# A change to a kernel

A Trainium2 kernel in raw Bass. Each change is traced through the code before it is run; then its result is given, and at the end why.

## The inputs

From the reference program:

~~~python
kernel_name = 'mk_gnn_resnorm_d2_gnn_r8_f81ab7'
~~~

The reference program's inputs, by name, type and shape:

~~~text
x: float32 [6250, 256]
src: int32 [106250]
dst: int32 [106250]
edge_weight: float32 [106250]
edge_weight_n2: float32 [106250]
L0_gnn_batch_ptr: int32 [65]
L0_gnn_W_rel: float32 [256, 256]
L0_gnn_b_rel: float32 [256]
L0_gnn_W_root: float32 [256, 256]
L0_gnn_ln1_w: float32 [256]
L0_gnn_ln1_b: float32 [256]
L0_gnn_W1: float32 [256, 256]
L0_gnn_b1: float32 [256]
L0_gnn_ln2_w: float32 [256]
L0_gnn_ln2_b: float32 [256]
L0_gnn_W2: float32 [256, 256]
L0_gnn_b2: float32 [256]
L1_gnn_gamma: float32 [256]
L1_gnn_beta: float32 [256]
L1_gnn_W_in: float32 [256, 256]
L1_gnn_b_in: float32 [256]
L1_gnn_W_out: float32 [256, 256]
L1_gnn_b_out: float32 [256]
L1_gnn_W_x2i: float32 [512, 512]
L1_gnn_b_x2i: float32 [512]
L1_gnn_W_h2h: float32 [256, 512]
~~~

## The kernel

This version passes the check below. Parts that the changes do not touch are left out, as marked.

~~~python
import concourse.bass as bass
from concourse import mybir
from contextlib import ExitStack
F32 = mybir.dt.float32
I32 = mybir.dt.int32
ALU = mybir.AluOpType
ACT = mybir.ActivationFunctionType
AX = mybir.AxisListType
ENG = mybir.EngineType
N = 6250
E = 106250
D = 256
P = 128
EPS = 1e-5
NB = -(-N // P)
NP = NB * P
LAST = N - (NB - 1) * P
UN = 8
NC = -(-E // (P * 2 * UN)) * 2 * UN
NS = -(-(NC + NB - 1) // (2 * UN)) * 2 * UN
IT = NS // (2 * UN)
TJ = -(-(NS + 12) // P)
TW = TJ * P
# ... lines 24 to 31 stand in the diff
    ctx = ExitStack()
    with ctx:
        def sb(name, shape, dt=F32):
            return ctx.enter_context(nc.sbuf_tensor(name, shape, dt))
        sems = []
        def sem(name):
            s = ctx.enter_context(nc.semaphore(name))
            sems.append(s)
            return s
        y_dram = nc.dram_tensor("y_nodes", (NP, D), F32, kind="Internal").ap()
        part_dram = nc.dram_tensor("gate_parts", (NP, 2 * D), F32, kind="Internal").ap()
        list_dram = {k: nc.dram_tensor(f"{k}_list", (P * NS, F), I32, kind="Internal").ap() for k in ("dst", "src")}
# ... lines 44 to 62 stand in the diff
        blk_i = sb("blk_i", [P, BW], I32)
        blk_f = sb("blk_f", [P, BW])
        blk_n = sb("blk_n", [P, BW])
        t_i = sb("t_i", [P, TJ], I32)
        t_f = sb("t_f", [P, TJ])
        ones = sb("ones", [P, P])
        ident = sb("ident", [P, P])
        ltri = sb("ltri", [P, P])
        cnt = sb("cnt", [P, BW])
        off = {k: sb(f"off_{k}", [P, BW]) for k in ("dst", "src")}
        tw = sb("tw", [P, 12, BW])
        twi = sb("twi", [P, BW], I32)
        ge = sb("ge", [P, TJ, NB - 1])
        bad = sb("bad", [P, 1])
        flag = sb("flag", [P, 1])
        flag_i = sb("flag_i", [P, 1], I32)
# ... lines 79 to 82 left out
        b1row = acc_a[:, 20 * D:21 * D]
        st_row = sb("st_row", [P, 2, D])
        gb = sb("gb", [P, 2, KT])
        stc = sb("stc", [P, 2, KT])
        bio = sb("bio", [P, 2, KT])
        brl = sb("brl", [P, KT])
# ... lines 89 to 95 stand in the diff
        stats = sb("stats", [P, KT, NB, 6])
        fst = sb("fst", [P, KT, 2])
        epsc = sb("epsc", [P, 1])
        mhalf = sb("mhalf", [P, 1])
        st6 = sb("st6", [P, 6, 6])
        mv = sb("mv", [P, 6, 2])
        rsd = sb("rsd", [P, 12])
        wk = acc_b[:, :]
        src_i = wk[:, 0:NC].bitcast(I32)
        dst_i = wk[:, NC:2 * NC].bitcast(I32)
        dnx_i = wk[:, 2 * NC:3 * NC].bitcast(I32)
        w_f = wk[:, 3 * NC:4 * NC]
        w2_f = wk[:, 4 * NC:5 * NC]
        src_rec = wk[:, 5 * NC:8 * NC].bitcast(I32).rearrange("p (c f) -> p c f", f=F)
        blk = {"dst": wk[:, 8 * NC:9 * NC], "src": wk[:, 9 * NC:10 * NC]}
# ... lines 111 to 116 stand in the diff
        wx = raw[:, 5 * 512:9 * 512].rearrange("p (t n) -> p t n", t=2 * KT)
# ... lines 118 to 134 stand in the diff
        s_wt = sem("weights_loaded")
        s_io = sem("iotas_made")
        s_cst = sem("constants_made")
        s_dve = sem("vector_chain")
        s_dead = sem("dead_lists_written")
        s_cnt = sem("counts_ready")
        s_tot = sem("totals_ready")
        s_tr = sem("tables_to_transpose")
        s_trd = sem("tables_transposed")
# ... lines 144 to 149 stand in the diff
        s_stg = {k: sem(f"{k}_scatter_staged") for k in ("dst", "src")}
        s_sct = {k: [sem(f"{k}_scattered{h}") for h in range(2)] for k in ("dst", "src")}
        s_rel = {k: sem(f"{k}_list_loaded") for k in ("dst", "src")}
        s_fw = sem("fused_weights_in_psum")
# ... lines 154 to 165 stand in the diff
        s_ve = sem("variance_shifted")
        d = {n: sem(n) for n in (
            "xs_loaded0", "xs_loaded1", "agg_scaled", "agg_transposed", "aggT_copied", "z1_ready", "z1_stats",
            "z1_std", "z1_norm", "r1_relu", "r1_transposed", "rT_copied", "z2_ready", "z2_stats", "z2_std",
            "o_stats", "o_std", "y_ready", "y_stored0", "y_stored1", "y_transposed", "y_statted", "rc_ready",
# ... lines 171 to 179 left out
        def wait_apart(eng, s, val):
            eng.wait_ge(s, val)
            eng.sem_inc(s_apart[eng.engine], 1)
        def tiles(eng, body):
            body(0)
# ... lines 185 to 195 stand in the diff
            sp.dma_start(xs[:, 0, :], a["x"][0:P, :]).then_inc(d["xs_loaded0"], 16)
            sp.dma_start(xT[:, 0, :].rearrange("p (t n) -> p t n", t=KT), a["xT"][:, :, 0:P]).then_inc(d["xs_loaded0"], 16)
        def tile_loads_r(sp, t, h):
            sp.wait_ge(d["o_stats"], t - 1)
            sp.dma_start(xs[:, h, :], a["x"][bass.ds(t * P, P), :]).then_inc(d[f"xs_loaded{h}"], 16)
            sp.dma_start(xT[:, h, :].rearrange("p (t n) -> p t n", t=KT),
                         a["xT"][:, :, bass.ds(t * P, P)]).then_inc(d[f"xs_loaded{h}"], 16)
        def y_store(sp, t, h):
            sp.wait_ge(d["y_ready"], t + 1)
            sp.dma_start(y_dram[bass.ds(t * P, P), :], yo[:, h, :]).then_inc(d[f"y_stored{h}"], 16)
        def p_load(sp, t):
            sp.dma_start(p_y, y_dram[bass.ds(t * P, P), :]).then_inc(d["p_y_loaded"], 16)
        def p_store(sp, t):
            sp.wait_ge(d["p_out_ready"], t + 2)
            sp.dma_start(part_dram[bass.ds(t * P, P), :], p_out).then_inc(d["p_out_stored"], 16)
            sp.wait_ge(d["p_out_stored"], 16 * t + 16)
            sp.sem_inc(d["p_out_free"], 1)
        def f_load(sp, t, q):
            sp.dma_start(yt[:, q, :], y_dram[bass.ds(t * P, P), :]).then_inc(d[f"f_loaded{q}"], 16)
            sp.dma_start(part[:, q, :], part_dram[bass.ds(t * P, P), :]).then_inc(d[f"f_loaded{q}"], 16)
        def out_store(sp, t, h):
            sp.wait_ge(d["f_out"], t + 1)
            sp.dma_start(out[bass.ds(t * P, P), :], fo[:, h, :]).then_inc(d[f"out_stored{h}"], 16)
        @block.sync
        def _(sp):
            for t, v in ((dst_i, a["dst_pc"]), (dnx_i, a["dnx_pc"]), (src_i, a["src_pc"]), (w_f, a["w_pc"]), (w2_f, a["w2_pc"])):
                sp.dma_start(t, v).then_inc(s_in, 16)
# ... lines 223 to 234 stand in the diff
                reload_list(sp, "dst")
            tile_loads(sp, 0)
            def pair(i):
                for h in (1, 0):
                    t = 2 * i + (2 - h)
                    tile_loads_r(sp, t, h)
# ... lines 241 to 250 stand in the diff
                p_load(sp, t + 1)
                p_store(sp, t)
            p_store(sp, NB - 1)
            sp.wait_ge(s_add, C_ADD + 3 * NS)
            for t in range(4):
# ... lines 256 to 263 left out
            with sp.Fori(0, (NB - 1) // 4 - 1) as i:
# ... lines 265 to 270 left out
        def scatter_pool(pool, k):
            src = lists()[k][0]
            pool.wait_ge(s_dead, 32)
            pool.wait_ge(s_pos[k], 1)
            def body(i):
                for h in range(2):
                    c = 2 * UN * i + UN * h
                    ge_(pool, s_sct[k][h], 16 * UN * i)
                    nc.gpsimd.tensor_copy(sc_s[:, h, :, :], src[:, bass.ds(c, UN), :]).then_inc(s_stg[k], 1)
                    nc.gpsimd.tensor_copy(pos_s[:, h, :], pos_i[:, bass.ds(c, UN)]).then_inc(s_stg[k], 1)
                    wait_apart(pool, s_stg[k], 4 * i + 2 * h + 2)
                    for j in range(UN):
                        nc.gpsimd.indirect_dma_start(
                            out=list_dram[k], out_offset=bass.IndirectOffsetOnAxis(ap=pos_s[:, h, j:j + 1], axis=0),
                            in_=sc_s[:, h, j, :], in_offset=None).then_inc(s_sct[k][h], 16)
            body(0)
            with pool.Fori(1, NC // (2 * UN)) as i:
                body(i)
        def gather_pool(pool, table, phase):
# ... lines 290 to 296 stand in the diff
                            in_offset=bass.IndirectOffsetOnAxis(ap=rec_s[:, h, j, 0:1], axis=0),
                        ).then_inc(s_gat[UN * h + j], 16)
        @block.gpsimd
        def _(pool):
# ... lines 301 to 312 stand in the diff
            nc.gpsimd.affine_select(out=ident[:, :], in_=ident[:, :], compare_op=ALU.not_equal, fill=1.0, base=0,
# ... lines 314 to 320 stand in the diff
            nc.gpsimd.memset(one3[0:1, :], 0.0)
            nc.gpsimd.memset(epsc[:, :], EPS)
            nc.gpsimd.memset(mhalf[:, :], -0.5).then_inc(s_cst, 1)
            pool.wait_ge(s_flag, 1)
            uns = pool.value_load(flag_i[0:1, 0:1], min_val=0, max_val=1)
            with pool.If(uns > 0):
                scatter_pool(pool, "dst")
            gather_pool(pool, a["x"], 0)
            scatter_pool(pool, "src")
# ... lines 330 to 334 left out
            def h_tile(t, q):
                pool.wait_ge(d[f"f_loaded{q}"], 8 * (t - q) + 32)
                nc.gpsimd.tensor_tensor(hh[:, q, :], yt[:, q, :], st_row[:, 0, :], ALU.mult).then_inc(s_hm, 1)
                pool.wait_ge(s_hm, t + 1)
                nc.gpsimd.tensor_tensor(hh[:, q, :], hh[:, q, :], st_row[:, 1, :], ALU.add).then_inc(d["h_ready"], 1)
            def rstd(t, h):
                pool.wait_ge(d["f_stats"], t + 3)
                nc.gpsimd.tensor_tensor(rsd[:, 4 + h:5 + h], mv[:, h, 1:2], epsc[:, :], ALU.add).then_inc(s_ve, 1)
# ... lines 343 to 353 left out
            with pool.Fori(0, (NB - 1) // 4 - 1) as i:
# ... lines 355 to 357 left out
        def scale_act(act, phase, first=0, end=IT, extra=None):
            with act.Fori(first, end) as i:
                for s in range(2 * UN):
                    t = 2 * UN * i + s
                    act.wait_ge(s_gat[s], 16 * (IT * phase) + 16 * i + 16)
                    act.wait_ge(s_mm, phase * NS + t + 1)
                    nc.scalar.activation(msg[:, s % RING, 0:D + 1], g_row[:, s, :], ACT.Copy,
                                         scale=rec_s[:, s // UN, s % UN, 2:3].bitcast(F32)).then_inc(s_msg, 1)
                    if extra is not None:
                        extra(i, s)
        @block.scalar
        def _(act):
            raw_loads = [
# ... lines 371 to 379 left out
                (gb[:, 0, :], a["gamma"]), (gb[:, 1, :], a["beta"]), (bx[0:1, :], a["b_x2i"]),
# ... lines 381 to 386 left out
            def a_tile(t, h):
                act.wait_ge(d["rc_ready"], t + 1)
                act.wait_ge(d["agg_transposed"], t + 1)
                nc.scalar.activation(aggS[:, h, :], acc_a[:, bass.ds(t * AW, D)], ACT.Copy,
                                     scale=rsd[:, h:h + 1]).then_inc(d["agg_scaled"], 1)
                act.wait_ge(d["agg_transposed"], t + 3)
# ... lines 393 to 412 left out
            b_tile(NB - 1, 0)
            act.wait_ge(d["bn_stats_ready"], 1)
            nc.scalar.activation(rsd[:, 8:8 + KT], fst[:, :, 1], ACT.Sqrt, bias=epsc[:, 0:1]).then_inc(d["bn_std"], 1)
            act.wait_ge(s_gdt, 1)
# ... lines 417 to 423 stand in the diff
                if s == 6:
                    act.wait_ge(d["p_transposed"], t + 2)
                    act.wait_ge(d["p_product"], t + 1)
                    nc.scalar.copy(p_yT, ps[4][:, 0:D])
# ... lines 428 to 433 left out
            scale_act(act, 2, NB, IT)
            def s_tile(t, h):
                ge_(act, d["f_transposed"], t - 1)
                nc.scalar.copy(s2S[:, h, :], acc_b[:, bass.ds(t * AW, D)]).then_inc(d["s2_staged"], 1)
# ... lines 438 to 446 left out
            act.wait_ge(s_add, C_ADD + 3 * NS)
# ... lines 448 to 458 left out
            with act.Fori(1, (NB - 1) // 2 - 1) as i:
                pair(i)
            pair((NB - 1) // 2 - 1)
            g_tile(NB - 1, 0)
        def steps_pe(pe, phase, first=0, end=IT, extra=None):
# ... lines 464 to 473 stand in the diff
        @block.tensor
        def _(pe):
            pe.wait_ge(s_cst, 1)
            def totals(n):
                pe.wait_ge(s_cnt, n + 1)
                nc.tensor.matmul(ps[6][:, 0:BW], ones[:, :], cnt[:, :], start=True, stop=True)
                nc.tensor.matmul(ps[6][:, 64:64 + BW], ltri[:, :], cnt[:, :], start=True, stop=True).then_inc(s_tot, 1)
                if n == 0:
                    pe.wait_ge(s_flt, 1)
# ... lines 483 to 488 stand in the diff
            for lhs, k0 in ((wrel, 0), (wroot, 1)):
                for m in range(KT):
                    for k in range(KT):
                        last = nc.tensor.matmul(ps[k0][:, m * D:(m + 1) * D], lhs[:, k, m * P:(m + 1) * P], w1T[:, k, :],
                                                start=(k == 0), stop=(k == KT - 1))
                last.then_inc(s_fw, 1)
            for k in range(KT):
                last = nc.tensor.matmul(ps[2][:, 0:D], brb[:, k, :], w1T[:, k, :], start=(k == 0), stop=(k == KT - 1))
            last.then_inc(s_fw, 1)
            n = 1
            for q, lhs in enumerate((winT, woutT)):
                for m in range(KT):
# ... lines 501 to 503 left out
                    for k in range(KT):
                        last = nc.tensor.matmul(ps[bank][:, :], lhs[:, k, m * P:(m + 1) * P], wx[:, q * KT + k, :],
                                                start=(k == 0), stop=(k == KT - 1))
                    last.then_inc(s_fw, 1)
# ... lines 508 to 510 left out
            nc.tensor.matmul(ps[5][0:3, :], one3[0:1, :], bx[0:1, :], start=False, stop=True).then_inc(s_fw, 1)
# ... lines 512 to 514 left out
            def a_tile(t, h):
                pe.wait_ge(d["agg_scaled"], t + 1)
                pe.wait_ge(d["aggT_copied"], t + 1)
                for k in range(KT):
                    last = nc.tensor.transpose(ps[0][:, k * P:(k + 1) * P], aggS[:, h, k * P:(k + 1) * P], ident[:, :])
                last.then_inc(d["agg_transposed"], 1)
# ... lines 521 to 525 left out
                for k in range(KT):
                    last = nc.tensor.matmul(ps[1][:, 0:D], aggT[:, h, k * P:(k + 1) * P], wP[:, k, :], start=False, stop=(k == KT - 1))
                last.then_inc(d["z1_ready"], 1)
            def b_tile(t, h):
                pe.wait_ge(d["r1_relu"], t + 1)
                pe.wait_ge(d["rT_copied"], t)
                for k in range(KT):
                    last = nc.tensor.transpose(ps[2][:, k * P:(k + 1) * P], u1[:, h, k * P:(k + 1) * P], ident[:, :])
                last.then_inc(d["r1_transposed"], 1)
                pe.wait_ge(d["rT_copied"], t + 1)
                pe.wait_ge(d["z2_stats"], t)
                for k in range(KT):
                    last = nc.tensor.matmul(ps[3][:, 0:D], rT[:, h, k * P:(k + 1) * P], w2T[:, k, :], start=(k == 0), stop=(k == KT - 1))
                last.then_inc(d["z2_ready"], 1)
                pe.wait_ge(d["y_ready"], t + 1)
                pe.wait_ge(d["y_statted"], t)
                for k in range(KT):
                    last = nc.tensor.transpose(ps[4][:, k * P:(k + 1) * P], yo[:, h, k * P:(k + 1) * P], ident[:, :])
                last.then_inc(d["y_transposed"], 1)
# ... lines 545 to 552 left out
            for q in range(2):
                for k in range(KT):
                    last = nc.tensor.matmul(ps[5][:, q * D + k * P:q * D + (k + 1) * P], spread[q][:, k, :], ident[:, :],
                                            start=True, stop=True)
            n = 0
            for q, wt in enumerate((b1w, b2w, wh)):
                for k in range(KT):
                    last = nc.tensor.matmul(ps[6][0:3, :], sel3[:, 2 + q, k, :], wt[:, k, :], start=(n == 0), stop=(n == 3 * KT - 1))
                    n += 1
            last.then_inc(d["bn_rows_in_psum"], 1)
            pe.wait_ge(s_gdt, 1)
            steps_pe(pe, 1)
            def p_pe(t, s):
                if s == 4:
# ... lines 567 to 569 left out
                    for q, v in enumerate((p_y, p_s1)):
                        for k in range(KT):
                            last = nc.tensor.transpose(ps[4][:, (q * KT + k) * P:(q * KT + k + 1) * P],
                                                       v[:, k * P:(k + 1) * P], ident[:, :])
                    last.then_inc(d["p_transposed"], 1)
                for n, (lhs, wt, k) in enumerate([(l, w, k) for l, w in ((p_yT, wh), (p_s1T, b1w)) for k in range(KT)]):
                    if s == 8 + n:
# ... lines 577 to 579 left out
                        last = nc.tensor.matmul(ps[5][:, :], lhs[:, k * P:(k + 1) * P], wt[:, k, :],
                                                start=(n == 0), stop=(n == 2 * KT - 1))
                        if n == 2 * KT - 1:
                            last.then_inc(d["p_product"], 1)
            steps_pe(pe, 2, 0, NB, p_pe)
            steps_pe(pe, 2, NB, IT)
            def c_tile(t, h):
# ... lines 587 to 590 left out
                for k in range(KT):
                    nc.tensor.transpose(ps[h][:, k * P:(k + 1) * P], s2S[:, h, k * P:(k + 1) * P], ident[:, :])
                nc.tensor.transpose(ps[6 + h][0:3, 0:P], rs3s[:, h, :], ident[:, :]).then_inc(d["f_transposed"], 1)
            def m_tile(t, h, q):
                pe.wait_ge(d[f"f_loaded{q}"], 8 * (t - q) + 32)
                pe.wait_ge(d["gates_ready"], t + 1)
                nc.tensor.matmul(ps[2 + h][:, :], ident[:, :], part[:, q, :], start=True, stop=False)
# ... lines 598 to 608 left out
            with pe.Fori(1, (NB - 1) // 4) as i:
# ... lines 610 to 612 left out
        def _(dve):
            v = nc.vector
            chain = [0, 0]
            def link(ins, apart=False):
                chain[0] += 1
                ins.then_inc(s_dve, 1)
                if apart:
                    wait_apart(dve, s_dve, chain[1] + chain[0])
                else:
                    dve.wait_ge(s_dve, chain[1] + chain[0])
            class looped:
                def __init__(self, n, per):
                    self.n, self.per = n, per
                def start(self, i):
                    self.at = chain[0]
                    chain[1] = i * self.per
                def end(self):
# ... lines 630 to 636 stand in the diff
                dve.sem_inc(s, c)
            dve.wait_ge(s_cst, 1)
            v.tensor_copy(node_f[:, :], node_i[:, :])
            v.tensor_copy(blk_f[:, :], blk_i[:, :])
            v.tensor_copy(t_f[:, :], t_i[:, :])
            v.memset(cnt[:, :], 0.0)
            v.memset(off["dst"][:, :], 0.0)
            v.memset(off["src"][:, :], 0.0)
            v.memset(stp[:, :], 0.0)
            v.memset(tw[:, :, :], 0.0)
            v.memset(rank_p, 0.0)
            link(v.memset(one3[0:1, 2:3], 1.0))
            link(v.tensor_scalar(blk_n[:, :], blk_f[:, :], float(P), None, ALU.mult))
            dve.wait_ge(s_in, 80)
# ... lines 651 to 657 stand in the diff
            def counts(k):
                lp = looped(NB, 1)
                with dve.Fori(0, NB) as b:
                    lp.start(b)
                    link(v.tensor_scalar(mask, blk[k], blk_f[:, bass.ds(b, 1)], None, ALU.is_equal, ALU.add,
                                         accum_out=cnt[:, bass.ds(b, 1)]))
                    lp.end()
# ... lines 665 to 668 left out
            def step_tables(k, n):
                T = lambda q: tw[:, q, :]
                tot, nsA, ns, inc, first, D_, E_, fc, lc, tmp = (T(q) for q in range(10))
                link(v.tensor_copy(tot, ps[6][:, 0:BW]))
                link(v.tensor_scalar(tmp, tot, 127.0, None, ALU.add))
                shifted(nsA, tmp)
                if k == "dst":
                    link(v.tensor_tensor_scan(E_, tot, tot, 0.0, ALU.add, ALU.max))
# ... lines 677 to 682 left out
                    link(v.scalar_tensor_tensor(ns, ns, 1.0, tmp, ALU.add, ALU.mult))
                    link(v.tensor_tensor(tmp, nsA, ns, ALU.subtract))
                    link(v.scalar_tensor_tensor(ns, tmp, flag[:, 0:1], ns, ALU.mult, ALU.add))
                else:
                    link(v.tensor_copy(ns, nsA))
                link(v.tensor_tensor_scan(inc, ns, ns, 0.0, ALU.add, ALU.max))
                link(v.tensor_tensor(first, inc, ns, ALU.subtract))
                link(v.scalar_tensor_tensor(off[k][:, 0:BW], first, float(P), ps[6][:, 64:64 + BW], ALU.mult, ALU.add))
                gt = ge[:, :, :]
                link(v.tensor_tensor(gt, t_f[:, :].unsqueeze(2).broadcast_to((P, TJ, NB - 1)),
                                     inc[:, 0:NB - 1].unsqueeze(1).broadcast_to((P, TJ, NB - 1)), ALU.is_ge))
                link(v.tensor_reduce(stp[:, TJ:2 * TJ], gt, AX.X, ALU.add))
                if k == "dst":
                    link(v.tensor_tensor(D_, fc, first, ALU.subtract))
                    link(v.scalar_tensor_tensor(tmp, D_, flag[:, 0:1], D_, ALU.mult, ALU.subtract))
                    link(v.tensor_tensor(lc[:, 0:NB - 1], tmp[:, 0:NB - 1], tmp[:, 1:NB], ALU.subtract))
                    link(v.tensor_tensor(gt, gt, lc[:, 0:NB - 1].unsqueeze(1).broadcast_to((P, TJ, NB - 1)), ALU.mult))
                    link(v.tensor_reduce(stp[:, 0:TJ], gt, AX.X, ALU.add))
                    link(v.tensor_tensor(stp[:, 0:TJ], stp[:, 0:TJ], t_f[:, :], ALU.add))
# ... lines 702 to 714 stand in the diff
                link(v.copy_predicated(rank_p, mask.bitcast(I32), scan))
            def positions(k):
                link(v.tensor_scalar(scan, rank_p, 1.0, None, ALU.subtract))
                link(v.tensor_copy(shr, scan))
                mi = mask.bitcast(I32)
                link(v.tensor_single_scalar(mi, shr, P - 1, ALU.bitwise_and))
                link(v.tensor_single_scalar(shr, shr, 7, ALU.arith_shift_right))
                link(v.scalar_tensor_tensor(pos_i, mi, float(NS), shr, ALU.mult, ALU.add))
                dve.sem_inc(s_pos[k], 1)
            records("dst", dst_i, src_i, w_f)
# ... lines 725 to 727 left out
            counts("dst")
# ... lines 729 to 732 left out
            step_tables("dst", 0)
            records("src", src_i, dst_i, w2_f)
            dve.wait_ge(s_wt, 16 * 20)
            for k in range(KT):
                v.tensor_scalar(brb[:, k, :], ones[:, :], brl[:, k:k + 1], None, ALU.mult)
# ... lines 738 to 744 left out
            v.tensor_tensor(cb[:, :], ps[2][:, 0:D], b1row, ALU.add).then_inc(s_fwc, 1)
# ... lines 746 to 750 left out
            v.memset(acc_a[:, :], 0.0).then_inc(s_az, 1)
            counts("src")
            dve.sem_inc(s_cnt, 1)
            dve.wait_ge(s_tot, 3)
            step_tables("src", 1)
# ... lines 756 to 758 left out
            with dve.If(uns > 0):
                lp = looped(NB, 3)
                with dve.Fori(0, NB) as b:
                    lp.start(b)
                    rank_block("dst", b)
                    lp.end()
                positions("dst")
                dve.wait_ge(s_rel["dst"], 16)
                used = chain[0] - keep
            with dve.If(uns < 1):
                dve.sem_inc(s_dve, used)
            dve.wait_ge(s_dve, chain[0])
            def load_table(k, at, top):
# ... lines 772 to 820 stand in the diff
                link(v.scalar_tensor_tensor(z, z, mv[:, q, 0:1], w, ALU.subtract, ALU.mult))
                return v.scalar_tensor_tensor(o, z, rsd[:, rs:rs + 1], b, ALU.mult, ALU.add)
            def count_tile(t, h):
                ge_(dve, d["agg_scaled"], t)
                link(v.tensor_scalar(rsd[:, h:h + 1], acc_a[:, bass.ds(t * AW + D + 1, 1)], 1.0, None, ALU.max))
                v.reciprocal(rsd[:, h:h + 1], rsd[:, h:h + 1]).then_inc(d["rc_ready"], 1)
            def a_tile(t, h):
                count_tile(t, h)
                dve.wait_ge(d["z1_ready"], t + 3)
                link(v.tensor_tensor(zs1, ps[1][:, 0:D], cb[:, :], ALU.add))
# ... lines 831 to 835 left out
            def b_tile(t, h):
                dve.wait_ge(d["z2_ready"], t + 3)
                link(v.tensor_tensor(zs2, ps[3][:, 0:D], rows[:, 4, :], ALU.add))
# ... lines 839 to 842 left out
                link(v.scalar_tensor_tensor(zs2, zs2, 0.0, xs[:, h, :], ALU.max, ALU.add))
# ... lines 844 to 848 left out
                v.tensor_scalar(yo[:, h, :], zs2, mv[:, 4 + h, 0:1], rsd[:, 6 + h:7 + h], ALU.subtract, ALU.mult).then_inc(d["y_ready"], 1)
            def y_stats(t, last):
                dve.wait_ge(d["y_transposed"], t + 1)
                m = LAST if last else P
                for k in range(KT):
                    ins = v.bn_stats(stats[:, k, bass.ds(t, 1), :].rearrange("p o c -> p (o c)"), ps[4][:, k * P:k * P + m])
                ins.then_inc(d["y_statted"], 1)
            PER = 2 * (1 + 2 + 2 + 2 + 3 + 1 + 1 + 1)
# ... lines 857 to 863 left out
            lp = looped((NB - 1) // 2 - 1, PER)
            with dve.Fori(1, (NB - 1) // 2) as i:
                lp.start(i - 1)
                pair(i)
                lp.end()
# ... lines 869 to 871 left out
            for k in range(KT):
                ins = v.bn_aggr(fst[:, k, :], stats[:, k, :, :].rearrange("p b c -> p (b c)"))
            ins.then_inc(d["bn_stats_ready"], 1)
            dve.wait_ge(d["bn_std"], 1)
            link(v.reciprocal(rsd[:, 8:8 + KT], rsd[:, 8:8 + KT]))
            link(v.tensor_tensor(stc[:, 0, :], rsd[:, 8:8 + KT], gb[:, 0, :], ALU.mult))
            link(v.tensor_tensor(stc[:, 1, :], fst[:, :, 0], stc[:, 0, :], ALU.mult))
# ... lines 879 to 881 left out
            for q in range(2):
                for k in range(KT):
                    ins = v.tensor_scalar(spread[q][:, k, :], ones[:, :], stc[:, q, k:k + 1], None, ALU.mult)
            ins.then_inc(d["bn_cols"], 1)
            dve.wait_ge(d["bn_rows_in_psum"], 1)
            v.tensor_copy(st_row[:, :, :].rearrange("p q n -> p (q n)"), ps[5][:, :]).then_inc(d["bn_rows_copied"], 1)
            v.tensor_tensor(r3[:, :], r3[:, :], ps[6][0:3, :], ALU.add)
            for wt in (b1w, b2w, wh):
                for k in range(KT):
                    v.tensor_scalar(wt[:, k, :], wt[:, k, :], stc[:, 0, k:k + 1], None, ALU.mult)
            v.memset(acc_a[:, :], 0.0)
            for h in range(2):
                dve.wait_ge(s_sct["src"][h], 16 * NC // 2)
            dve.wait_ge(s_stg["src"], 2 * NC // UN)
            v.memset(acc_b[:, :], 0.0)
            dve.wait_ge(d["y_stored0"], 16 * ((NB + 1) // 2))
# ... lines 898 to 906 stand in the diff
            def s_tile(t, h):
                ge_(dve, d["f_transposed"], t - 1)
                v.tensor_copy(rs3s[:, h, :], rs3[:, bass.ds(t, 1), :].rearrange("p o c -> p (o c)")).then_inc(d["rs3_staged"], 1)
            def c_tile(t, h):
# ... lines 911 to 913 left out
            def o_tile(t, h, q):
# ... lines 915 to 918 left out
                link(v.tensor_tensor(dd, dd, g_, ALU.mult))
                link(v.tensor_tensor(oo[:, h, :], n_, yt[:, q, :], ALU.add))
                link(v.tensor_tensor(oo[:, h, :], oo[:, h, :], dd, ALU.add))
                link(v.bn_stats(st6[:, h, :], oo[:, h, :]), True)
                v.bn_aggr(mv[:, h, :], st6[:, h, :]).then_inc(d["f_stats"], 1)
            def n_tile(t, h):
                dve.wait_ge(d["f_rstd"], t + 1)
                ge_(dve, d[f"out_stored{h}"], 8 * t - (8 if h else 0))
                v.tensor_scalar(fo[:, h, :], oo[:, h, :], mv[:, h, 0:1], rsd[:, 6 + h:7 + h], ALU.subtract, ALU.mult).then_inc(d["f_out"], 1)
# ... lines 928 to 942 left out
            lp = looped((NB - 1) // 4 - 2, 20)
            with dve.Fori(1, (NB - 1) // 4 - 1) as i:
                lp.start(i - 1)
                four(i)
                lp.end()
# ... lines 948 to 951 left out
def kernel(**inputs):
# ... lines 953 to 956 left out
    def edges(v, fill, shift=0):
        full = np.full(NC * P + 1, fill, v.dtype)
        full[:E] = v
        return np.ascontiguousarray(full[shift:shift + NC * P].reshape(NC, P).T)
# ... lines 961 to 966 left out
    arrays = {
        "x": x, "xT": np.ascontiguousarray(x.T.reshape(KT, P, NP).transpose(1, 0, 2)),
        "src_pc": edges(g["src"], NP - 1), "dst_pc": edges(g["dst"], NP - 1), "dnx_pc": edges(g["dst"], NP - 1, 1),
# ... lines 970 to 981 left out
    ins = {k: nc.dram_tensor(k, v.shape, mybir.dt.from_np(v.dtype), kind="ExternalInput").ap() for k, v in arrays.items()}
    out = nc.dram_tensor("out", (N, D), F32, kind="ExternalOutput").ap()
    build(nc, ins, out)
    r = run_bass_kernel_spmd(nc, [arrays], core_ids=[0])
    return r.results[0]["out"]
~~~

## The check

Each version is built for the chip and then run in the instruction-level simulator with its race detector on. The run must end, and the outputs must be finite and agree with the reference within bounds. A version can fail by a data race, a semaphore race, a deadlock, NaN or inf, wrong values, a read of memory that it has not written, or a refusal by the build. The simulator fills memory that was never written with NaN and refuses most reads of bytes that still belong to an earlier tile.

## Change 1, to the kernel above

~~~diff
--- before.py
+++ after.py
@@ -24,8 +24,12 @@
 F = 3
 AW = D + 2
 KT = D // P
+RING = 4
+HOTS = 8
+LAG = 6
 AHEAD = 12
-RING = 4
+SG = 4
+NR = NS + 16
 BW = 56
 assert BW >= IT >= NB
 def build(nc, a, out):
@@ -44,19 +48,22 @@
         steps_dram = {k: nc.dram_tensor(f"{k}_steps", (2 * TJ, P), I32, kind="Internal").ap() for k in ("dst", "src")}
         acc_a = sb("acc_a", [P, NB * AW])
         acc_b = sb("acc_b", [P, NB * AW])
-        rec = {"dst": sb("rec_dst", [P, NS, F], I32), "src": sb("rec_src", [P, NS, F], I32)}
+        rec_a = sb("rec_a", [P, NR, F], I32)
+        rec_b = sb("rec_b", [P, NR, F], I32)
         gath = sb("gath", [P, 2 * UN * (D + 1)])
         g_row = gath[:, :].rearrange("p (s d) -> p s d", d=D + 1)
         msg = sb("msg", [P, RING, AW])
-        oneh = sb("oneh", [P, RING, P])
+        oneh = sb("oneh", [P, HOTS, P])
         rec_s = sb("rec_s", [P, 2, UN, F], I32)
         ranks = sb("ranks", [P, 2 * NC])
         rank_p = ranks[:, 0:NC]
         pos_i = ranks[:, NC:2 * NC].bitcast(I32)
         pos_s = sb("pos_s", [P, 2, UN], I32)
         sc_s = sb("sc_s", [P, 2, UN, F], I32)
-        tab = {k: sb(f"tab_{k}", [1, 2 * TW], I32) for k in ("dst", "src")}
+        tab = {"dst": sb("tab_dst", [1, 2 * TW], I32),
+               "src": sb("tab_src", [1, TW], I32)}
         stp = sb("stp", [P, 16])
+        step_n = sb("step_n", [P, TW])
         stp_i = sb("stp_i", [2 * TJ, P], I32)
         node_i = sb("node_i", [P, P], I32)
         node_f = sb("node_f", [P, P])
@@ -89,7 +96,6 @@
         brb = sb("brb", [P, KT, P])
         sel3 = sb("sel3", [P, 5, KT, 3])
         one3 = sb("one3", [1, 3])
-        bx = sb("bx", [1, 2 * D])
         r3 = sb("r3", [3, 2 * D])
         rs3 = sb("rs3", [P, NB, 3])
         rs3s = sb("rs3s", [P, 2, 3])
@@ -111,6 +117,7 @@
         mask = wk[:, 10 * NC:11 * NC]
         scan = wk[:, 11 * NC:12 * NC]
         shr = wk[:, 12 * NC:13 * NC].bitcast(I32)
+        bx = wk[0:1, 13 * NC:13 * NC + 2 * D]
         raw = acc_a[:, 0:20 * D]
         wrel, wroot, w1T = (raw[:, k * 512:(k + 1) * 512].rearrange("p (t n) -> p t n", t=KT) for k in range(3))
         winT, woutT = (raw[:, (3 + k) * 512:(4 + k) * 512].rearrange("p (t n) -> p t n", t=KT) for k in range(2))
@@ -118,17 +125,18 @@
         gd = gath[:, 0:16 * D].rearrange("p (s d) -> p s d", d=D)
         xs, xT, aggS, aggT, u1, rT, yo = (gd[:, 2 * k:2 * k + 2, :] for k in range(7))
         zs1, zs2 = gd[:, 14, :], gd[:, 15, :]
-        rd = rec["dst"][:, :, :].rearrange("p c f -> p (c f)").bitcast(F32)[:, 0:10 * D].rearrange("p (s d) -> p s d", d=D)
+        rd = rec_b[:, :, :].rearrange("p c f -> p (c f)").bitcast(F32)[:, 0:10 * D].rearrange("p (s d) -> p s d", d=D)
         p_y, p_s1, p_yT, p_s1T = (rd[:, k, :] for k in range(4))
         p_out = rd[:, 4:6, :].rearrange("p s d -> p (s d)")
         yt, hh = (gd[:, 4 * k:4 * k + 4, :] for k in range(2))
         part = gd[:, 8:16, :].rearrange("p (s g) d -> p s (g d)", g=2)
         gn = ranks[:, 0:4 * D].rearrange("p (s d) -> p s d", d=D)
         s2S = ranks[:, 4 * D:6 * D].rearrange("p (s d) -> p s d", d=D)
-        rs = rec["src"][:, :, :].rearrange("p c f -> p (c f)").bitcast(F32)[:, 0:10 * D].rearrange("p (s d) -> p s d", d=D)
+        rs = rec_a[:, :, :].rearrange("p c f -> p (c f)").bitcast(F32)[:, 0:10 * D].rearrange("p (s d) -> p s d", d=D)
         s2T, oo, fo = (rs[:, 2 * k:2 * k + 2, :] for k in range(3))
         dd = rs[:, 6, :]
         r3T = oneh[0:3, 0:2, :]
+        spr = gath[:, 0:TJ * P].rearrange("p (j n) -> p j n", j=TJ)
         spread = [gd[:, q, :].rearrange("p (t n) -> p t n", t=KT) for q in range(2)]
         ps = [ctx.enter_context(nc.psum_tensor(f"ps{k}", [P, 512], F32)) for k in range(8)]
         s_in = sem("edges_loaded")
@@ -144,6 +152,8 @@
         s_tbi = sem("tables_in_rows")
         s_tbs = sem("tables_stored")
         s_tbl = sem("tables_loaded")
+        s_spr = sem("step_blocks_spread")
+        s_sprd = sem("step_blocks_in_psum")
         s_flag = sem("flag_ready")
         s_flt = sem("flag_summed")
         s_pos = {k: sem(f"{k}_positions_ready") for k in ("dst", "src")}
@@ -154,12 +164,13 @@
         s_fwc = sem("fused_weights_copied")
         s_az = sem("sums_zeroed")
         s_rec = sem("records_staged")
+        s_exp = sem("group_in_stepwise_list")
         s_gat = [sem(f"gathered{k}") for k in range(2 * UN)]
         s_msg = sem("message_scaled")
         s_oh = sem("one_hot_made")
         s_mm = sem("step_multiplied")
         s_add = sem("step_added")
-        C_MSG, C_OH, C_MM, C_ADD = 2 * UN, UN, RING, RING
+        C_MSG, C_MM, C_ADD = 2 * UN, RING, RING
         s_apart = {ENG.Pool: sem("pool_waited"), ENG.DVE: sem("vector_waited")}
         s_gdt = sem("ring_and_sums_reset")
         s_hm = sem("h_scaled")
@@ -185,11 +196,11 @@
             with eng.Fori(1, (NB - 1) // 2) as i:
                 body(i)
         def lists():
-            return {"dst": (rec["dst"], 0), "src": (src_rec, 1)}
+            return {"dst": (rec_a, 0), "src": (src_rec, 1)}
         def reload_list(sp, k):
             for h in range(2):
                 sp.wait_ge(s_sct[k][h], 16 * NC // 2)
-            sp.dma_start(rec[k][:, :, :].rearrange("p c f -> p (c f)"),
+            sp.dma_start(rec_a[:, 0:NS, :].rearrange("p c f -> p (c f)"),
                          list_dram[k].rearrange("(p c) f -> p (c f)", p=P)).then_inc(s_rel[k], 16)
         def tile_loads(sp, t):
             sp.wait_ge(s_add, C_ADD + NS)
@@ -223,12 +234,12 @@
             sp.wait_ge(s_io, 2)
             for k in ("dst", "src"):
                 sp.dma_start(list_dram[k].rearrange("(p c) f -> p (c f)", p=P),
-                             rec["src"][:, :, :].rearrange("p c f -> p (c f)")).then_inc(s_dead, 16)
+                             rec_b[:, 0:NS, :].rearrange("p c f -> p (c f)")).then_inc(s_dead, 16)
             for n, k in enumerate(("dst", "src")):
                 sp.wait_ge(s_tbi, n + 1)
                 sp.dma_start(steps_dram[k], stp_i[:, :]).then_inc(s_tbs, 16)
                 sp.wait_ge(s_tbs, 16 * n + 16)
-                sp.dma_start(tab[k][:, :], steps_dram[k].rearrange("a b -> (a b)")[None, :]).then_inc(s_tbl, 16)
+                sp.dma_start(tab[k][:, :], (steps_dram[k] if k == "dst" else steps_dram[k][TJ:2 * TJ, :]).rearrange("a b -> (a b)")[None, :]).then_inc(s_tbl, 16)
             sp.wait_ge(s_flag, 1)
             uns = sp.value_load(flag_i[0:1, 0:1], min_val=0, max_val=1)
             with sp.If(uns > 0):
@@ -241,10 +252,11 @@
                     y_store(sp, 2 * i + (1 - h), 1 - h)
             tiles(sp, pair)
             y_store(sp, NB - 1, 0)
+            sp.wait_ge(s_exp, 2 * IT)
             reload_list(sp, "src")
             sp.wait_ge(d["y_stored0"], 16 * ((NB + 1) // 2))
             sp.wait_ge(d["y_stored1"], 16 * (NB // 2))
-            sp.wait_ge(s_rec, 2 * (NS + AHEAD))
+            sp.wait_ge(s_rec, NS + AHEAD + NS // SG + 2)
             p_load(sp, 0)
             with sp.Fori(0, NB - 1) as t:
                 sp.wait_ge(d["p_transposed"], t + 2)
@@ -290,7 +302,10 @@
             with pool.Fori(0, IT) as i:
                 for h in range(2):
                     for j in range(UN):
-                        pool.wait_ge(s_rec, phase * (NS + AHEAD) + 2 * UN * i + UN * h + j + 1)
+                        if phase == 0:
+                            pool.wait_ge(s_rec, 2 * UN * i + UN * h + j + 1)
+                        elif (UN * h + j) % SG == 0:
+                            pool.wait_ge(s_rec, NS + AHEAD + (phase - 1) * (NS // SG + 2) + 4 * i + (UN * h + j) // SG + 1)
                         wait_apart(pool, s_msg, phase * NS + 2 * UN * i + UN * h + j + 1)
                         nc.gpsimd.indirect_dma_start(
                             out=g_row[:, UN * h + j, 0:D], out_offset=None, in_=table,
@@ -301,12 +316,12 @@
             nc.gpsimd.iota(node_i[:, :], pattern=[[1, P]], base=0, channel_multiplier=0).then_inc(s_io, 1)
             nc.gpsimd.iota(blk_i[:, :], pattern=[[1, BW]], base=0, channel_multiplier=0)
             nc.gpsimd.iota(t_i[:, :], pattern=[[P, TJ]], base=0, channel_multiplier=1)
-            nc.gpsimd.memset(rec["src"][:, :, 0], 0)
-            nc.gpsimd.memset(rec["src"][:, :, 1].bitcast(F32), -1.0)
-            nc.gpsimd.memset(rec["src"][:, :, 2], 0).then_inc(s_io, 1)
-            nc.gpsimd.memset(rec["dst"][:, NC:NS, 0], 0)
-            nc.gpsimd.memset(rec["dst"][:, NC:NS, 1].bitcast(F32), -1.0)
-            nc.gpsimd.memset(rec["dst"][:, NC:NS, 2], 0)
+            nc.gpsimd.memset(rec_b[:, :, 0], 0)
+            nc.gpsimd.memset(rec_b[:, :, 1].bitcast(F32), -1.0)
+            nc.gpsimd.memset(rec_b[:, :, 2], 0).then_inc(s_io, 1)
+            nc.gpsimd.memset(rec_a[:, NC:NR, 0], 0)
+            nc.gpsimd.memset(rec_a[:, NC:NR, 1].bitcast(F32), -1.0)
+            nc.gpsimd.memset(rec_a[:, NC:NR, 2], 0)
             nc.gpsimd.memset(ones[:, :], 1.0).then_inc(s_io, 1)
             nc.gpsimd.memset(ident[:, :], 0.0).then_inc(s_io, 1)
             pool.wait_ge(s_io, 4)
@@ -314,7 +329,6 @@
                                     pattern=[[-1, P]], channel_multiplier=1)
             nc.gpsimd.affine_select(out=ltri[:, :], in_=ones[:, :], compare_op=ALU.is_gt, fill=0.0, base=0,
                                     pattern=[[1, P]], channel_multiplier=-1)
-            nc.gpsimd.memset(g_row[:, :, D:D + 1], 1.0)
             nc.gpsimd.memset(msg[:, :, D + 1:D + 2], 1.0)
             nc.gpsimd.memset(rs3[:, :, 2:3], 1.0)
             nc.gpsimd.memset(sel3[:, :, :, :], 0.0)
@@ -417,7 +431,7 @@
             scale_act(act, 1)
             def p_act(t, s):
                 if s == 1:
-                    act.wait_ge(s_rec, 2 * (NS + AHEAD))
+                    act.wait_ge(s_rec, NS + AHEAD + NS // SG + 2)
                     act.wait_ge(s_add, C_ADD + 2 * NS)
                     act.wait_ge(d["p_transposed"], t + 1)
                     nc.scalar.copy(p_s1, acc_a[:, bass.ds(t * AW, D)]).then_inc(d["p_s1_staged"], 1)
@@ -464,10 +478,10 @@
             with pe.Fori(first, end) as i:
                 for s in range(2 * UN):
                     t = 2 * UN * i + s
-                    pe.wait_ge(s_oh, C_OH + phase * NS + t + 1)
+                    pe.wait_ge(s_oh, phase * (NS + LAG) + t + 1)
                     pe.wait_ge(s_msg, C_MSG + phase * NS + t + 1)
                     pe.wait_ge(s_add, phase * NS + t + 1)
-                    nc.tensor.matmul(ps[s % RING][:, 0:AW], oneh[:, s % RING, :], msg[:, s % RING, :],
+                    nc.tensor.matmul(ps[s % RING][:, 0:AW], oneh[:, s % HOTS, :], msg[:, s % RING, :],
                                      start=True, stop=True).then_inc(s_mm, 1)
                     if extra is not None:
                         extra(i, s)
@@ -483,6 +497,11 @@
                     nc.tensor.matmul(ps[6][:, 128:129], ones[:, :], bad[:, :], start=True, stop=True).then_inc(s_tot, 1)
                 pe.wait_ge(s_tr, n + 1)
                 nc.tensor.transpose(ps[7][0:2 * TJ, 0:P], stp[:, 0:2 * TJ], ident[:, :]).then_inc(s_trd, 1)
+                if n == 0:
+                    pe.wait_ge(s_spr, 1)
+                    for j in range(TJ):
+                        last = nc.tensor.matmul(ps[j // 4][:, j % 4 * P:(j % 4 + 1) * P], spr[:, j, :], ident[:, :], start=True, stop=True)
+                    last.then_inc(s_sprd, 1)
             totals(0)
             pe.wait_ge(s_wt, 16 * 20)
             pe.wait_ge(s_fwc, 1)
@@ -630,7 +649,7 @@
                     assert chain[0] - self.at == self.per, (chain[0] - self.at)
                     chain[0] = self.at + self.n * self.per
                     chain[1] = 0
-            for s, c in ((s_msg, C_MSG), (s_oh, C_OH), (s_mm, C_MM), (s_add, C_ADD), (d["agg_transposed"], 2),
+            for s, c in ((s_msg, C_MSG), (s_mm, C_MM), (s_add, C_ADD), (d["agg_transposed"], 2),
                          (d["z1_ready"], 2), (d["z2_ready"], 2), (d["aggT_copied"], 1), (d["f_stats"], 2),
                          (d["f_product"], 2), (d["gates_ready"], 2), (d["p_transposed"], 1), (d["p_product"], 1),
                          (d["p_out_free"], 1), (d["p_out_ready"], 1), (d["p_copied"], 1)):
@@ -651,7 +670,11 @@
             def records(k, key_i, row_i, wt):
                 r = lists()[k][0]
                 link(v.tensor_copy(r[:, 0:NC, 0], row_i))
-                link(v.tensor_copy(r[:, 0:NC, 1].bitcast(F32), key_i))
+                if k == "dst":
+                    link(v.tensor_copy(r[:, 0:NC, 1].bitcast(F32), key_i))
+                else:
+                    link(v.tensor_single_scalar(shr, key_i, P - 1, ALU.bitwise_and))
+                    link(v.tensor_copy(r[:, 0:NC, 1].bitcast(F32), shr))
                 link(v.tensor_copy(r[:, 0:NC, 2].bitcast(F32), wt))
                 link(v.tensor_single_scalar(shr, key_i, 7, ALU.arith_shift_right))
                 link(v.tensor_copy(blk[k], shr))
@@ -702,13 +725,19 @@
                     link(v.tensor_scalar(stp[:, 0:TJ], stp[:, 0:TJ], tmp[:, 0:1], None, ALU.subtract))
                     link(v.tensor_scalar(tmp[:, 0:1], flag[:, 0:1], float(NS - 1 - NC), float(NC), ALU.mult, ALU.add))
                     link(v.tensor_scalar(stp[:, 0:TJ], stp[:, 0:TJ], tmp[:, 0:1], None, ALU.min))
-                else:
-                    link(v.tensor_scalar(stp[:, 0:TJ], t_f[:, :], float(NS - 1), None, ALU.min))
                 dve.sem_inc(s_tr, 1)
                 dve.wait_ge(s_trd, n + 1)
                 if n:
                     dve.wait_ge(s_tbs, 16 * n)
                 v.tensor_copy(stp_i[:, :], ps[7][0:2 * TJ, 0:P]).then_inc(s_tbi, 1)
+                if n == 0:
+                    for j in range(TJ):
+                        ins = v.tensor_scalar(spr[:, j, :], ones[:, :], stp[:, TJ + j:TJ + j + 1], None, ALU.mult)
+                    ins.then_inc(s_spr, 1)
+                    dve.wait_ge(s_sprd, 1)
+                    link(v.memset(g_row[:, :, D:D + 1], 1.0))
+                    link(v.tensor_scalar(step_n[:, 0:4 * P], ps[0][:, :], float(P), None, ALU.mult))
+                    link(v.tensor_scalar(step_n[:, 4 * P:TW], ps[1][:, 0:TW - 4 * P], float(P), None, ALU.mult))
             def rank_block(k, b):
                 link(v.tensor_scalar(mask, blk[k], blk_f[:, bass.ds(b, 1)], None, ALU.is_equal))
                 link(v.tensor_tensor_scan(scan, mask, mask, off[k][:, bass.ds(b, 1)], ALU.add, ALU.max), True)
@@ -772,49 +801,74 @@
                 return nc.values_load_multi_w_load_instructions(
                     tab[k][0:1, bass.ds(at, UN)], engines=[ENG.DVE], min_val=0, max_val=top,
                     skip_runtime_bounds_check_because="the chip clamps chunks to the list, and counts blocks up to the last")[1]
-            def stage(k, chunk, slot):
-                v.tensor_copy(rec_s[:, slot // UN, slot % UN, :],
-                              rec[k][:, bass.ds(chunk, 1), :].rearrange("p o f -> p (o f)")).then_inc(s_rec, 1)
-            def sum_steps(k, acc, phase, extra=None, per=0):
-                LAG = 3
+            def sum_steps(k, acc, phase, ranges, extra=None, per=0):
+                staged = (0, NS + AHEAD, NS + AHEAD + NS // SG + 2)[phase]
                 dve.wait_ge(s_tbl, 32)
                 if phase:
-                    dve.wait_ge(s_rec, phase * (NS + AHEAD))
+                    dve.wait_ge(s_rec, staged)
+                    dve.wait_ge(s_oh, phase * (NS + LAG))
                     dve.wait_ge(s_mm, phase * NS + RING)
-                for g in range(-(-AHEAD // UN)):
-                    chunks = load_table(k, UN * g, NS - 1)
-                    for j in range(min(UN, AHEAD - UN * g)):
-                        stage(k, chunks[j], UN * g + j)
-                lp = looped(IT, per)
-                with dve.Fori(0, IT) as i:
-                    lp.start(i)
+                def stage_one(chunk, slot):
+                    v.tensor_copy(rec_s[:, slot // UN, slot % UN, :],
+                                  rec_a[:, bass.ds(chunk, 1), :].rearrange("p o f -> p (o f)")).then_inc(s_rec, 1)
+                def stage_some(t, slot):
+                    src = rec_b if k == "dst" else rec_a
+                    v.tensor_copy(rec_s[:, slot // UN, slot % UN:slot % UN + SG, :], src[:, bass.ds(t, SG), :]).then_inc(s_rec, 1)
+                def hot(t, slot):
+                    node = rec_s[:, slot // UN, slot % UN, 1:2].bitcast(F32)
+                    o = oneh[:, slot % HOTS, :]
+                    if k == "dst":
+                        v.tensor_scalar(o, node_f[:, :], step_n[:, bass.ds(t, 1)], node, ALU.add, ALU.is_equal).then_inc(s_oh, 1)
+                    else:
+                        v.tensor_scalar(o, node_f[:, :], node, None, ALU.is_equal).then_inc(s_oh, 1)
+                if phase == 0:
+                    for g in range(-(-AHEAD // UN)):
+                        chunks = load_table(k, UN * g, NS - 1)
+                        for j in range(min(UN, AHEAD - UN * g)):
+                            stage_one(chunks[j], UN * g + j)
+                else:
+                    for g in range(2):
+                        stage_some(SG * g, SG * g)
+                for t in range(LAG):
+                    dve.wait_ge(s_rec, staged + (t + 1 if phase == 0 else t // SG + 1))
+                    hot(t, t)
+                def body(i):
                     for h in range(2):
                         g = 2 * i + h
-                        chunks = load_table(k, UN * g + AHEAD, NS - 1)
-                        blocks = load_table(k, TW + UN * g, NB - 1)
-                        def hot(j):
+                        if phase == 0:
+                            chunks = load_table(k, UN * g + AHEAD, NS - 1)
+                        blocks = load_table(k, (TW if k == "dst" else 0) + UN * g, NB - 1)
+                        for j in range(UN):
                             t = UN * g + j
-                            dve.wait_ge(s_mm, phase * NS + t + 1)
-                            v.tensor_scalar(oneh[:, (UN * h + j) % RING, :], node_f[:, :], blk_n[:, bass.ds(blocks[j], 1)],
-                                            rec_s[:, h, j, 1:2].bitcast(F32), ALU.add, ALU.is_equal).then_inc(s_oh, 1)
-                        def add(j):
-                            t = UN * g + j
+                            s = UN * h + j
+                            if phase == 0 and j == 0:
+                                dve.wait_ge(s_rec, t + UN)
+                                v.tensor_copy(rec_b[:, bass.ds(t, UN), :], rec_s[:, h, :, :]).then_inc(s_exp, 1)
+                            dve.wait_ge(s_mm, phase * NS + t + LAG - HOTS + 1 + RING)
+                            if phase == 0:
+                                dve.wait_ge(s_rec, t + LAG + 1)
+                            else:
+                                dve.wait_ge(s_rec, staged + 4 * i + (s + LAG) // SG + 1)
+                            hot(t + LAG, (s + LAG) % (2 * UN))
+                            if phase == 0:
+                                if j == UN - (AHEAD - UN):
+                                    dve.wait_ge(s_exp, g + 1)
+                                stage_one(chunks[j], (s + AHEAD) % (2 * UN))
+                            elif (s + LAG) % SG == 0:
+                                stage_some(t + LAG + SG, (s + LAG + SG) % (2 * UN))
                             dve.wait_ge(s_add, phase * NS + t + RING)
                             dve.wait_ge(s_mm, phase * NS + t + RING + 1)
                             o = acc[:, bass.ds(blocks[j] * AW, AW)]
-                            v.tensor_tensor(o, o, ps[(UN * h + j) % RING][:, 0:AW], ALU.add).then_inc(s_add, 1)
-                        for j in range(UN):
-                            dve.wait_ge(s_rec, phase * (NS + AHEAD) + UN * g + j + 1)
-                            hot(j)
-                            stage(k, chunks[j], (UN * h + j + AHEAD) % (2 * UN))
-                            if j >= LAG:
-                                add(j - LAG)
-                        for j in range(UN - LAG, UN):
-                            add(j)
-                    if extra is not None:
-                        extra(i)
-                    lp.end()
-            sum_steps("dst", acc_a, 0, extra=lambda i: rank_block("src", i), per=3)
+                            v.tensor_tensor(o, o, ps[s % RING][:, 0:AW], ALU.add).then_inc(s_add, 1)
+                for first, end, ex in ranges:
+                    lp = looped(end - first, per if ex else 0)
+                    with dve.Fori(first, end) as i:
+                        lp.start(i - first if first else i)
+                        body(i)
+                        if ex:
+                            extra(i)
+                        lp.end()
+            sum_steps("dst", acc_a, 0, ((0, IT, True),), extra=lambda i: rank_block("src", i), per=3)
             positions("src")
             def norm(o, z, q, w, b, rs):
                 link(v.reciprocal(rsd[:, rs:rs + 1], rsd[:, rs:rs + 1]))
@@ -898,9 +952,9 @@
             dve.wait_ge(d["y_stored1"], 16 * (NB // 2))
             link(v.memset(g_row[:, :, D:D + 1], 1.0))
             dve.sem_inc(s_gdt, 1)
-            sum_steps("dst", acc_a, 1)
+            sum_steps("dst", acc_a, 1, ((0, IT, False),))
             dve.wait_ge(s_rel["src"], 16)
-            sum_steps("src", acc_b, 2)
+            sum_steps("src", acc_b, 2, ((0, IT, False),))
             dve.wait_ge(s_add, C_ADD + 3 * NS)
             for q, acc in enumerate((acc_a, acc_b)):
                 link(v.tensor_copy(rs3[:, :, q:q + 1], acc[:, :].rearrange("p (b c) -> p b c", c=AW)[:, :, D:D + 1]))
~~~

### Trace

**Step 1. Hunks in order.**
- Constants: HOTS=8, LAG=6, SG=4 and NR are added.
- rec_a and rec_b replace the two `rec` lists; oneh doubles to 8 slots; `tab["src"]` halves; step_n is new; bx moves into wk.
- `rd` views rec_b, `rs` views rec_a, and `spr` views gath.
- Semaphores s_spr, s_sprd and s_exp are added; C_OH goes.
- reload_list targets rec_a. The SP DMAs for dead lists and tables change source, there is a new wait on s_exp, and the threshold of the wait on s_rec changes.
- The Pool gather waits on s_rec by phase; list memsets change; the g_row ones memset moves to DVE.
- ACT's s_rec threshold changes. PE's s_oh threshold and oneh slot change. PE gains spread matmuls into ps[0] and ps[1].
- DVE: records keeps the low bits for src, step_tables builds step_n, and sum_steps is rewritten.

**Step 2. Sizes.** NB=49, NC=832, NS=880, IT=55, TJ=7, TW=896, NR=896. Per-partition growth is 384 (lists) + 2048 (oneh) + 3584 (step_n) − 3584 (tab) − 2048 (bx) = 384 bytes. The total cannot be formed because sb lines are left out. bx ends at 13·832+512 = 11328, inside acc_b's 49·258 = 12642, and past shr's end at 10816.

**Step 3. Is step_n right?** spr[q,j,m] holds stp[q,TJ+j]. The matmul with ident gives out[m,n] = stp[n,TJ+j], and t_f is p + 128·j, so column 128j+n is the block of that step. j=0..3 fill ps[0]; j=4..6 fill ps[1][0:384], matching `ps[1][:, 0:TW - 4 * P]`. Each matmul has start=True on its own columns, and the Trainium skill's PSUM page says that flag clears bits over the bank, not data, so the neighbours survive. DVE reads after `dve.wait_ge(s_sprd, 1)`. spr shares gath with column D of g_row, but the ones memset follows the same wait, and gathers need s_rec, which comes later on DVE. This holds.

**Step 4. src one-hot without a block.** records("src") stores key & 127, and hot compares it with node_f alone. Src steps each belong to one block (off = first·128 + prefix), and empty places hold −1. `shr` is linked before its reuse. The src table keeps rows TJ:2TJ, loaded from index 0, and 872+8 ≤ 896. Closed.

**Step 5. Phase 0, oneh and rec_s.** Twelve stage_one calls give s_rec=12, and six hots give s_oh=6. At t=0, s=0: the export needs s_rec ≥ 8, which holds. The mm wait is for 0+6−8+1+4 = 3, met by the preset 4. hot(6) needs s_rec ≥ 7, which holds. At general t the wait t+3 means t−1 real multiplies, so step t−2, the former user of oneh[(t+6)%8], is finished. Staging step t+12 overwrites step t−4, also multiplied. From j=4 the stage enters the current half, and `dve.wait_ge(s_exp, g + 1)` protects the export. At t=879 hot(885) reads column 885 of 896. Totals are s_rec=892, s_oh=886, s_exp=110, and `phase * (NS + LAG)` = 886 agrees.

**Step 6. Does the rec_b export race with the dead-list DMAs?** SP sends rec_b to both lists with `.then_inc(s_dead, 16)`. The only printed wait on s_dead is in scatter_pool. With flag=1 DVE waits for s_rel["dst"], which follows the dst scatter and so s_dead. With flag=0 no printed line orders DVE's `v.tensor_copy(rec_b[:, bass.ds(t, UN), :], ...)` after those reads. s_tbl comes from later DMAs on the same queue, and the skill's DMA page says completion is not FIFO per issuing engine. This is a possible race that depends on whether dst is sorted, which the printed lines do not show; some DVE lines are also left out.

**Step 7. reload_list("src") over rec_a.** s_exp reaches 110 before the last eight stage_one reads. SP has however just passed y_store(NB−1), whose y_ready comes from DVE work after phase 0. Closed by that order.

**Step 8. Phase 1, first trip: are enough groups staged?** staged = 892. `for g in range(2): stage_some(SG * g, SG * g)` stages steps 0–3 and 4–7, so s_rec = 894. The six leading hots wait for 893 (t=0..3) and 894 (t=4,5). Both are met.
Loop, i=0:
- s=0: waits 892 + 0 + 6//4 + 1 = 894. Met; hot(6). (0+6)%4=2, so no stage.
- s=1: waits 892 + 7//4 + 1 = 894. Met; hot(7). 7%4=3, no stage.
- s=2: waits 892 + 8//4 + 1 = 895. s_rec is 894.

The next increment would be the stage at s=2, since (2+6)%4=0, but `stage_some` is issued after `hot(t + LAG, ...)`, which sits behind this wait. Can any other engine raise s_rec? The printed increments are only in stage_one and stage_some, both on DVE, and the other engines only wait on it. DVE therefore waits on its own later instruction.

**Step 9. Cross-check of indices.** The stage at s=2 would be for step t+LAG+SG = 2+6+4 = 12, while the prologue ended at step 7. Steps 8–11 are staged by no line, so the schedule itself lacks a group, and the wait at 895 is no mere miscount. The total 2 + 4·55 = 222 matches `NS // SG + 2`, so the end counts look consistent and do not expose the gap.

**Step 10. What follows the stop.** PE can multiply phase 1 steps 0 to 3; step 4 needs the add of step 0. Pool's gather of step 8 waits for 892 + 8//4 + 1 = 895 as well. DVE has added only steps 0 and 1, so the add of step 2 never comes. ACT and PE stop in turn. SP waits for s_rec = 1114. Nothing frees DVE.

**Step 11. Remaining places.** Fused-weight matmuls reuse ps[0] and ps[1] after `pe.wait_ge(s_fwc, 1)`; the first increment of s_fwc may lie in left-out lines, after the DVE copies. p_load into rec_b waits for 1114, after every phase 1 stage.

**Step 12. Weighing.** The stall in phase 1 at i=0, s=2 holds for any schedule and any data. The rec_b race of step 6 would be met earlier, but only if dst is sorted and the left-out lines hold no wait. The forecast is a hang.

Verdict before the run: it deadlocks (chance of passing: 3 in 100).

### Result

The version failed with a data race.

~~~text
RaceCondition: Single-core race (core 0)
WRITE(rec_b) without proper synchronization with prior op READ(rec_b) that updates dead_lists_written to 32, but this WRITE only waited on dead_lists_written >= 0. The prior op is SDMA packets on HWDGE queue of SP (qSPDynamicHW) engines 0,1,2,3,4,5,6,7,8,9,10,11,12,13,14,15 (#6 on engine 0).
Prior Instruction I-59 :  SP DMACopy out=[dt.int32@src_list_set:[[2640, 128], [1, 2640]]] in=[dt.int32@rec_b_set:[[2688, 128], [1, 2640]]] queue=qSPDynamicHW mode=Copy oob_is_err=True cce_op=AluOpType.bypass single_packet=False ant_dge_precooked=True  update:S[dead_lists_written]+=16
Current Instruction I-3207 : DVE TensorCopy out=[dt.int32@rec_b_set:R[DVE_tmp_3212][[2688, 128], [1, 24]]] in=[dt.int32@rec_s_set:[[48, 128], [1, 24]]]  update:S[group_in_stepwise_list]++1
~~~

## Trying a fix

Step 6 found this race. I-59, the SP copy from `rec_b` that brings `dead_lists_written` to 32, is unordered before I-3207, the DVE export into `rec_b`. DVE must wait for 32 itself. Step 8's missing third group would then stop phase 1, so its prologue and totals are mended too.

~~~diff
--- before.py
+++ after.py
@@ -257,5 +257,5 @@
             sp.wait_ge(d["y_stored0"], 16 * ((NB + 1) // 2))
             sp.wait_ge(d["y_stored1"], 16 * (NB // 2))
-            sp.wait_ge(s_rec, NS + AHEAD + NS // SG + 2)
+            sp.wait_ge(s_rec, NS + AHEAD + NS // SG + 3)
             p_load(sp, 0)
             with sp.Fori(0, NB - 1) as t:
@@ -306,5 +306,5 @@
                             pool.wait_ge(s_rec, 2 * UN * i + UN * h + j + 1)
                         elif (UN * h + j) % SG == 0:
-                            pool.wait_ge(s_rec, NS + AHEAD + (phase - 1) * (NS // SG + 2) + 4 * i + (UN * h + j) // SG + 1)
+                            pool.wait_ge(s_rec, NS + AHEAD + (phase - 1) * (NS // SG + 3) + 4 * i + (UN * h + j) // SG + 1)
                         wait_apart(pool, s_msg, phase * NS + 2 * UN * i + UN * h + j + 1)
                         nc.gpsimd.indirect_dma_start(
@@ -432,5 +432,5 @@
             def p_act(t, s):
                 if s == 1:
-                    act.wait_ge(s_rec, NS + AHEAD + NS // SG + 2)
+                    act.wait_ge(s_rec, NS + AHEAD + NS // SG + 3)
                     act.wait_ge(s_add, C_ADD + 2 * NS)
                     act.wait_ge(d["p_transposed"], t + 1)
@@ -803,6 +803,7 @@
                     skip_runtime_bounds_check_because="the chip clamps chunks to the list, and counts blocks up to the last")[1]
             def sum_steps(k, acc, phase, ranges, extra=None, per=0):
-                staged = (0, NS + AHEAD, NS + AHEAD + NS // SG + 2)[phase]
+                staged = (0, NS + AHEAD, NS + AHEAD + NS // SG + 3)[phase]
                 dve.wait_ge(s_tbl, 32)
+                dve.wait_ge(s_dead, 32)
                 if phase:
                     dve.wait_ge(s_rec, staged)
@@ -828,5 +829,5 @@
                             stage_one(chunks[j], UN * g + j)
                 else:
-                    for g in range(2):
+                    for g in range(3):
                         stage_some(SG * g, SG * g)
                 for t in range(LAG):
~~~

Both dead-list reads end before any export, and those DMAs wait only for `s_io`, so no cycle arises. Three groups give 895 before `hot(8)`; the loop continues at step 12. Each grouped phase now stages 223 groups, ending at column 891 of 896, and every phase base agrees at 1115. Slots reused at t held steps t-6 to t-3, already multiplied. Left-out lines, notably around `r3T` in `oneh`, remain the main risk. Chance of passing: 77 in 100.

The patched version passed the check.

The pass confirms that the race is gone and that no stall remains; the version was not run on a chip. The group hunks were not run alone. The patch cures the fault. The wait also holds the prologue staging, which touches no `rec_b` in phase 0, and repeats in phases 1 and 2; just before the export would do. "every phase base agrees at 1115" is false: `staged` is 0, 892 and 1115.

## Why change 1 failed

Rule: an engine's write over a DMA's source must be ordered after the DMA's read, for example by that DMA's full count, or that of a later DMA on the same queue that uses all its rings, through the engine's own wait or another engine that waited (message and the Trainium skill's DMA page). Before the change `rec["src"]` was the source, and its next printed writer, `reload_list(sp, "src")`, followed the src scatter, which waits for `s_dead`.

Second rule, for the stall found in steps 8 and 9: a prologue must stage every group that the loop's first waits count before the loop's own first stage.

On a chip nothing orders the pair either, though the read would have to be very late to lose data; harm was not run.

The trace in hindsight. Step 6 found the pair, but step 12 ranked it below the stall as met "only if dst is sorted". The printed lines do not show whether dst is sorted, so that condition could not be settled on print; they do show that without the unsorted branch no printed wait reaches DVE, and that phase 0 precedes phase 1. Step 12 itself says that the race would be met earlier on that path; its false step was to forecast the hang all the same, as if the sorted path would not be run. If the checked input is unsorted, DVE waits for `s_rel["dst"]`; the report of no wait therefore points to the sorted path, likely.

Steps 8 to 10 hold by recount, but that hang was not run. The patched version does not have it: `for g in range(3)` gives 895 at the start, and `NS // SG + 3` carries the total of 223.

To carry over. When a buffer that a DMA reads early gains a new writer, look on every branch to the writer for a wait on that DMA's own semaphore, on the writing engine or on one that it waits for. A wait inside a runtime `If` orders them only when that branch is taken. A later DMA's semaphore on the same queue does not suffice by itself: it can follow the earlier reads only within the rings that the later DMA uses.
